# A change to a kernel

A Trainium2 kernel in raw Bass. Each change is traced through the code before it is run; then its result is given, and at the end why.

## The inputs

From the reference program:

~~~python
kernel_name = 'mk_cond_seq_d2_seqx_r8_b1f871'
~~~

The reference program's inputs, by name, type and shape:

~~~text
x: float32 [2, 512, 128]
cond_1024: float32 [2, 128]
L0_cond_norm1_w: float32 [128]
L0_cond_film1_w: float32 [128, 256]
L0_cond_film1_b: float32 [256]
L0_cond_q_w: float32 [128, 128]
L0_cond_q_b: float32 [128]
L0_cond_k_w: float32 [128, 128]
L0_cond_k_b: float32 [128]
L0_cond_v_w: float32 [128, 128]
L0_cond_v_b: float32 [128]
L0_cond_proj_w: float32 [128, 128]
L0_cond_proj_b: float32 [128]
L0_cond_norm2_w: float32 [128]
L0_cond_film2_w: float32 [128, 256]
L0_cond_film2_b: float32 [256]
L0_cond_mlp_w1: float32 [128, 512]
L0_cond_mlp_b1: float32 [512]
L0_cond_mlp_w2: float32 [512, 128]
L0_cond_mlp_b2: float32 [128]
L1_cond_W_ada: float32 [128, 128]
L1_cond_b_ada: float32 [128]
L1_cond_ln1_g: float32 [128]
L1_cond_ln1_b: float32 [128]
L1_cond_Wqkv: float32 [3072, 128]
L1_cond_qn_g: float32 [64]
L1_cond_qn_b: float32 [64]
L1_cond_kn_g: float32 [64]
L1_cond_kn_b: float32 [64]
L1_cond_Wout: float32 [128, 1024]
L1_cond_mlp_g: float32 [128]
L1_cond_mlp_b: float32 [128]
L1_cond_Wgate: float32 [8, 128]
L1_cond_fc1s: float32 [8, 512, 128]
L1_cond_b1s: float32 [8, 512]
L1_cond_fc2s: float32 [8, 128, 512]
L1_cond_b2s: float32 [8, 128]
~~~

## The kernel

This version passes the check below. Parts that the changes do not touch are left out, as marked.

~~~python
from contextlib import ExitStack
import concourse.bass as bass
from concourse import mybir
P = 128
F32 = mybir.dt.float32
F32R = mybir.dt.float32r
BF16 = mybir.dt.bfloat16
I32 = mybir.dt.int32
ALU = mybir.AluOpType
ACT = mybir.ActivationFunctionType
AX = mybir.AxisListType.X
BYTES = {F32: 4, F32R: 4, BF16: 2, I32: 4}
# ... lines 13 to 19 left out
def wait(eng, semaphore, value):
    if isinstance(value, int) and value <= 0:
        return
    eng.wait_ge(semaphore, value)
def spread(ap, shape):
    return ap.unsqueeze(len(shape) - 1).to_broadcast(shape)
def film_attention_then_expert_choice(
# ... lines 27 to 30 left out
    B, N, D = x.shape
    TOK = B * N
    TC = TOK // P
    NC = N // P
    HD = qn_g.shape[0]
    H = Wqkv.shape[0] // 3 // HD
    WC = Wqkv.shape[0] // P
    KC = H * HD // P
    HID = mlp_w1.shape[1]
    HC = HID // P
    E, DD, _ = fc1s.shape
    CAP = TOK // E
# ... lines 43 to 49 stand in the diff
    CANDS = (1 << DIGIT) - 1
    DIGITS = BITS // DIGIT
    NOWHERE = 255.0
    assert D == P and CAP == P and B == 2 and NC == 4 and HD == 64 and HC == DC == 4 and E == 8
    ctx = ExitStack()
    with ctx:
# ... lines 56 to 65 left out
        def sem(name):
            return ctx.enter_context(nc.semaphore(name))
        pair0 = ctx.enter_context(nc.psum_tensor("pair0", [P, 2, 512], F32))
        bank = [pair0[:, 0, :], pair0[:, 1, :]]
        bank += [ctx.enter_context(nc.psum_tensor(f"bank{i}", [P, 512], F32)) for i in range(2, 4)]
        pair4 = ctx.enter_context(nc.psum_tensor("pair4", [P, 2, 512], F32))
        bank += [pair4[:, 0, :], pair4[:, 1, :]]
        pair = ctx.enter_context(nc.psum_tensor("pair", [P, 2, 512], F32))
        bank += [pair[:, 0, :], pair[:, 1, :]]
        keep = Area((nc.sbuf_base + 31) // 32 * 32)
        ident = keep("ident", [P, P])
        ones_bf = keep("ones_bf", [P, P], BF16)
        before_bf = keep("before_bf", [P, P], BF16)
        iota_row = keep("iota_row", [P, P])
# ... lines 80 to 85 stand in the diff
        cols = keep("cols", [P, NROWS])
        affine = keep("affine", [P, 3, 2, B])
        silu = keep("silu", [P, 3, B])
        x_att = keep("x_att", [P, TC, D])
        wout_T = keep("wout_T", [P, KC, D])
        wgate_T = keep("wgate_T", [P, E])
        table_call = keep("table_call", [P, 2])
        centre = keep("centre", [P, TC])
        sumsq = keep("sumsq", [P, TC])
        meansq = keep("meansq", [P, TC])
        rstd = keep("rstd", [P, TC])
# ... lines 97 to 137 left out
        loop = Area(max(early.at, experts.at))
        w_start = loop.at
        w_hi = loop("w_hi", [P, H, 2 * HD + D], F32R)
        w_lo = loop("w_lo", [P, H, 2 * HD + D], F32R)
        loop2_start = loop.at
        qk_sq = loop("qk_sq", [P, NC, 2, HD])
        qk_ss = loop("qk_ss", [P, NC, 2])
        qk_ms = loop("qk_ms", [P, NC, 2])
# ... lines 146 to 161 stand in the diff
        onehot_T = moe("onehot_T", [P, E, TOK], F32R)
        tn = moe2("tn", [P, TC, D])
        tn_hi = moe2("tn_hi", [P, TC, D], F32R)
        tn_lo = moe2("tn_lo", [P, TC, D], F32R)
# ... lines 166 to 194 left out
        early_in, late_in, film1_in, film2_in, wada_in, x_loaded, qkv_in, bcast_in, mlp_in, wqkv_in, wout_in, fc_in = (
            sem(n) for n in ("early_in", "late_in", "film1_in", "film2_in", "wada_in", "x_loaded", "qkv_in", "bcast_in", "mlp_in",
                             "wqkv_in", "wout_in", "fc_in"))
        proj_in = sem("proj_in")
        consts = sem("consts")
        act_step, dve_step, pool_step = sem("act_step"), sem("dve_step"), sem("pool_step")
        cols_T, cols_ready, cond_exp, silu_ready, film1_done, ada_done, affine_ready = (
            sem(n) for n in ("cols_T", "cols_ready", "cond_exp", "silu_ready", "film1_done",
                             "ada_done", "affine_ready"))
        norm_in, norm_sq, norm_ss, norm_rstd, norm_done, norm_T, h_act, h_dve, h_split = (
            sem(n) for n in ("norm_in", "norm_sq", "norm_ss", "norm_rstd", "norm_done", "norm_T",
                             "h_act", "h_dve", "h_split"))
        xpb_ready, xmb_ready = sem("xpb_ready"), sem("xmb_ready")
        qkv0_done, q0_ready, k0_ready, v0_ready = (
            sem(n) for n in ("qkv0_done", "q0_ready", "k0_ready", "v0_ready"))
        s0_done, max0_done, exp0_done, p0_ready, pT0_done, pT0_copied, o0_done, o0_copied, proj0_done, mid_ready = (
            sem(n) for n in ("s0_done", "max0_done", "exp0_done", "p0_ready", "pT0_done", "pT0_copied",
                             "o0_done", "o0_copied", "proj0_done", "mid_ready"))
        u0_done, gelu0_done, y0_done = sem("u0_done"), sem("gelu0_done"), sem("y0_done")
        wT_done, wT_copied, w_split = (sem(n) for n in ("wT_done", "wT_copied", "w_split"))
        centring_ready, centre_ready = sem("centring_ready"), sem("centre_ready")
        qkv_done, sq_done, ss_done, rstd_done, normed, v_taken, v_placed = (
            sem(n) for n in ("qkv_done", "sq_done", "ss_done", "rstd_done", "normed", "v_taken", "v_placed"))
        kqT_done, kq_affine, highs_done, lows_done, q_hi_moved, split_done, o_normed = (
            sem(n) for n in ("kqT_done", "kq_affine", "highs_done", "lows_done", "q_hi_moved", "split_done",
# ... lines 220 to 227 stand in the diff
        tn_means, tn_ss, tn_scale, tn_done, tn_high, tn_diff, tn_split = (
            sem(n) for n in ("tn_means", "tn_ss", "tn_scale", "tn_done", "tn_high", "tn_diff", "tn_split"))
        digit_step, cmp_done, count_done = sem("digit_step"), sem("cmp_done"), sem("count_done")
        masks_ready, ranks_done, taken_ready, slots_done, slots_ready, hots_done, gate_split = (
            sem(n) for n in ("masks_ready", "ranks_done", "taken_ready", "slots_done", "slots_ready",
                             "hots_done", "gate_split"))
        fcT_done, fcT_copied = sem("fcT_done"), sem("fcT_copied")
        xg_done, xg_ready, wslot_done, wslot_ready, hotT_done, hotT_copied = (
            sem(n) for n in ("xg_done", "xg_ready", "wslot_done", "wslot_ready", "hotT_done",
                             "hotT_copied"))
        w_rows_done, w_rows_copied = sem("w_rows_done"), sem("w_rows_copied")
        sum_copied, sumT_done = sem("sum_copied"), sem("sumT_done")
        fc1_done, gelu_done, fc2_done, y_ready, sum_done, final_ready, stored = (
            sem(n) for n in ("fc1_done", "gelu_done", "fc2_done", "y_ready", "sum_done", "final_ready",
                             "stored"))
        def banks_of(p):
            return {1: pair0, 3: pair4}.get(p, pair) if isinstance(p, int) else pair
        def in_banks(p):
# ... lines 246 to 272 stand in the diff
        def weight_bank(n):
            return bank[7] if n < QK_BANKS + WOUT_BANKS else bank[5 + n % 2]
        def weight_part(t, n):
            if n < QK_BANKS:
                kind, h0 = (1, 0)[n * 4 // KC], n * 8 % H
                return t[:, h0:h0 + 8, kind * HD:kind * HD + HD]
            m = n - QK_BANKS - WOUT_BANKS
            h0 = m // 2 * 8
            return t[:, h0:h0 + 8, 2 * HD:2 * HD + D].rearrange("p (k t) d -> p t k d", t=2)[:, m % 2, :, :]
        def weight_psum(n):
            return weight_bank(n)[:, :].rearrange("p (h d) -> p h d", d=HD if n < QK_BANKS else D)
# ... lines 284 to 301 left out
        def _(sp):
# ... lines 303 to 319 left out
            sp.wait_ge(qkv_done, 1)
# ... lines 321 to 324 left out
            sp.dma_start(b2_all[:, :, :], b2s.unsqueeze(0).to_broadcast([P, E, D])).then_inc(fc_in, 16)
            for half in range(2):
                sp.wait_ge(final_ready, half + 1)
                sp.dma_start(out[half].rearrange("(c p) d -> p c d", p=P),
                             final[:, half * NC:half * NC + NC, :]).then_inc(stored, 16)
            sp.wait_ge(stored, 32)
        @block.gpsimd
        def _(pool):
            steps = [0]
            def link(ins):
                steps[0] += 1
                ins.then_inc(pool_step, 1)
                pool.wait_ge(pool_step, steps[0])
            link(pool.memset(ident[:, :], 0.0))
            pool.affine_select(out=ident[:, :], in_=ident[:, :], compare_op=ALU.not_equal, fill=1.0, base=0,
                               pattern=[[-1, P]], channel_multiplier=1).then_inc(consts, 1)
            pool.memset(minus_half[:, :], -0.5).then_inc(consts, 1)
            link(pool.memset(ones_bf[:, :], 1.0))
# ... lines 343 to 345 left out
                      allow_small_or_imprecise_dtypes=True).then_inc(consts, 1)
            pool.wait_ge(consts, 4)
            link(pool.memset(centring[:, :], 0.0))
            link(pool.memset(centring[0:HD, 0:HD], -1.0 / HD))
# ... lines 350 to 357 stand in the diff
                link(pool.tensor_scalar(meansq[:, at], sumsq[:, at], 1.0 / D, eps, ALU.mult, ALU.add))
                pool.tensor_tensor(rstd[:, at], meansq[:, at], minus_half[:, at], ALU.pow).then_inc(norm_rstd, 1)
            norm_scale(0, 0, EPS0)
            norm_scale(0, 1, EPS0)
            pool.wait_ge(x_loaded, 16)
            pool.wait_ge(bcast_in, 48)
# ... lines 364 to 369 stand in the diff
                at = slice(b * NC, b * NC + NC)
                pool.wait_ge(norm_done, 3 + b)
                pool.tensor_tensor(x_mid[:, at, :], x_mid[:, at, :],
                                   mb0[:, :].unsqueeze(1).to_broadcast([P, NC, D]), ALU.add).then_inc(xmb_ready, 1)
            norm_scale(2, 0, EPS1)
            def piece_scale(p, lows_before):
                wait(pool, ss_done, p + 1)
                wait(pool, normed, p)
                wait(pool, lows_done, 2 * lows_before)
# ... lines 379 to 400 stand in the diff
            pool.wait_ge(centre_ready, 1)
            pool.tensor_tensor(xn[:, at, :], x_att[:, at, :], spread(centre[:, at], [P, NC, D]), ALU.add)\
# ... lines 403 to 412 stand in the diff
            pool.tensor_tensor(shift[:, :], centre[:, :], rstd[:, :], ALU.mult).then_inc(tn_scale, 1)
        @block.scalar
        def _(act):
# ... lines 416 to 424 left out
            act.activation(silu[:, 0, :], cols[:, 0:B], ACT.Exp, scale=-1.0).then_inc(cond_exp, 1)
            def into_h(k):
# ... lines 427 to 429 left out
                act.activation(h_T[:, 0:N], bank[1][:, :], ACT.Identity, bias=affine[:, k, 1, 0:1],
                               scale=affine[:, k, 0, 0:1]).then_inc(h_act, 1)
# ... lines 432 to 436 left out
            def turned0(g):
                act.wait_ge(pT0_done, g + 1)
                wait(act, o0_done, g - 1)
                act.activation(pT0[:, g % 2, :, :].rearrange("p c n -> p (c n)"), bank[3 + g % 2][:, :],
                               ACT.Copy).then_inc(pT0_copied, 1)
            def copy_weights(n):
                act.wait_ge(wT_done, n + 1)
                if n < QK_BANKS or n >= QK_BANKS + WOUT_BANKS:
                    act.activation(weight_part(w_hi, n), weight_psum(n), ACT.Copy).then_inc(wT_copied, 1)
                else:
                    m = n - QK_BANKS
                    act.activation(wout_T[:, 4 * m:4 * m + 4, :].rearrange("p c d -> p (c d)"),
                                   weight_bank(n)[:, :], ACT.Copy).then_inc(wT_copied, 1)
            for g in range(TC):
                act.wait_ge(max0_done, g + 1)
                wait(act, pT0_done, g - 1)
                act.activation(p0[:, g % 2, :], bank[1 + g % 2][:, :], ACT.Exp, bias=soft0[:, g, 0:1],
                               accum_out=soft0[:, g, 1:2]).then_inc(exp0_done, 1)
# ... lines 455 to 469 left out
            def gelu0(n):
                b, c = n // HC, n % HC
                act.wait_ge(u0_done, n + 1)
                act.activation(u0[:, c, b * N:b * N + N], bank[3 + n % 2][:, :], ACT.Gelu,
                               bias=col("mlp_b1", c)).then_inc(gelu0_done, 1)
# ... lines 475 to 479 left out
            act.activation(wgate_T[:, :], bank[6][:, 0:E], ACT.Copy).then_inc(wT_copied, 1)
# ... lines 481 to 484 left out
            act.wait_ge(norm_T, 5)
            for half in range(2):
                act.activation(h_T[:, half * (N // 2):(half + 1) * (N // 2)],
# ... lines 488 to 579 stand in the diff
                    act.activation(tn_sq[:, t, :], x_att[:, t, :], ACT.Identity, scale=-1.0 / D,
                                   accum_out=centre[:, t:t + 1]).then_inc(tn_means, 1)
                if b == 0:
                    act.wait_ge(xaT_done, 1)
                    act.activation(xa_T[:, 0:N], bank[6], ACT.Copy).then_inc(xaT_act, 1)
            act.wait_ge(logits_sub, 1)
            act.activation(gate_x[:, :, :], gate_x[:, :, :], ACT.Exp).then_inc(gate_exp, 1)
            act.activation(table_call[:, 1:2], minus_half[:, 0:1], ACT.Gelu_apprx_tanh)
            act.wait_ge(tn_means, TC)
            for t in range(TC):
                act.activation(tn_sq[:, t, :], x_att[:, t, :], ACT.Square, bias=centre[:, t:t + 1],
                               accum_out=sumsq[:, t:t + 1]).then_inc(tn_ss, 1)
            def copy_experts(n):
                act.wait_ge(fcT_done, n + 1)
                dst = fc1_T[:, n, :] if n < E else fc2_T[:, n - E, :, :].rearrange("p c d -> p (c d)")
                act.activation(dst, bank[1 + n % 4][:, :], ACT.Copy).then_inc(fcT_copied, 1)
# ... lines 596 to 601 left out
            for half in range(2):
                at = slice(half * NC, half * NC + NC)
                act.wait_ge(tn_done, NC * (half + 1))
                act.activation(tn_hi[:, at, :], tn[:, at, :], ACT.Copy).then_inc(tn_high, 1)
# ... lines 606 to 635 left out
            act.activation(sum_T[:, 0:N], bank[7], ACT.Copy).then_inc(sum_copied, 1)
        @block.vector
        def _(dve):
            steps = [0]
            def link(ins):
                steps[0] += 1
                ins.then_inc(dve_step, 1)
                dve.wait_ge(dve_step, steps[0])
            def sum_squares(k, b):
                dve.wait_ge(norm_sq, 2 * k + b + 1)
                at = slice(b * NC, b * NC + NC)
                dve.tensor_reduce(sumsq[:, at], sq0[:, at, :], AX, ALU.add).then_inc(norm_ss, 1)
# ... lines 648 to 652 left out
            def into_h(k):
                dve.wait_ge(norm_T, 2 * k + 2)
                dve.tensor_scalar(h_T[:, N:TOK], bank[2][:, :], affine[:, k, 0, 1:2], affine[:, k, 1, 1:2],
                                  ALU.mult, ALU.add).then_inc(h_dve, 1)
# ... lines 657 to 663 left out
            dve.tensor_tensor(silu[:, 2, :], silu[:, 1, :], cols[:, 0:B], ALU.mult).then_inc(silu_ready, 1)
# ... lines 665 to 689 left out
            for b in range(B):
                dve.wait_ge(qkv0_done, 3 * b + 1)
                dve.tensor_scalar(qT0[:, b * N:b * N + N], bank[3 + b][:, :], col("q_b"), float(D) ** -0.5,
                                  ALU.add, ALU.mult).then_inc(q0_ready, 1)
                dve.wait_ge(qkv0_done, 3 * b + 3)
                dve.tensor_tensor(v0[:, b * NC:b * NC + NC, :],
                                  bank[(7, 0)[b]][:, :].rearrange("p (c d) -> p c d", d=D),
                                  vb0[:, :].unsqueeze(1).to_broadcast([P, NC, D]), ALU.add).then_inc(v0_ready, 1)
            def attended0(b):
                dve.wait_ge(o0_done, NC * (b + 1))
                dve.tensor_copy(oT0[:, b * N:b * N + N], bank[5 + b][:, :]).then_inc(o0_copied, 1)
            def batch_out0(b):
                dve.wait_ge(proj0_done, b + 1)
                dve.wait_ge(xpb_ready, 1)
# ... lines 704 to 761 left out
            for half in range(2):
                dve.wait_ge(h_act, 3 + half)
                split_h(half * (N // 2), (half + 1) * (N // 2))
            def piece_ss(p):
                wait(dve, sq_done, p + 1)
                dve.tensor_reduce(qk_ss[:, :, :], qk_sq[:, :, :, :], AX, ALU.add).then_inc(sq_summed, 1)
                wait(dve, sq_summed, p + 1)
                wait(dve, rstd_done, p)
                dve.tensor_scalar(qk_ms[:, :, :], qk_ss[:, :, :], 1.0 / HD, EPS1, ALU.mult, ALU.add)\
                   .then_inc(ss_done, 1)
            def piece_norm(p, p_in):
                wait(dve, rstd_done, p + 1)
                wait(dve, v_taken, p + 1)
                wait(dve, kqT_done, p - 1)
                dve.tensor_tensor(qk_n[:, p_in % 2, :, :, :],
                                  in_banks(p)[:, :, 0:2 * HD].rearrange("p c (t d) -> p c t d", d=HD),
# ... lines 778 to 836 stand in the diff
            piece_norm(0, 0)
            block_out(1)
            dve.tensor_scalar(centre[:, NC:TC], centre[:, NC:TC], 1.0 / D, None, ALU.mult).then_inc(centre_ready, 1)
            piece_norm(1, 1)
            piece_high(0, 0)
            lows_here(0)
            sum_squares(2, 1)
            piece_high(1, 1)
            scaled(2, 1, xn)
            lows_here(1)
            for half in range(2):
                dve.wait_ge(h_act, 5 + half)
                split_h(N + half * (N // 2), N + (half + 1) * (N // 2))
            piece_ss(2)
# ... lines 851 to 862 stand in the diff
                dve.memset(cand[:, c, :], start).then_inc(digit_step, 1)
            dve.memset(thr[:, :], 0).then_inc(digit_step, 1)
            dve.wait_ge(xaT_done, 2)
            dve.tensor_copy(xa_T[:, N:TOK], bank[6]).then_inc(xaT_dve, 1)
            logits = bank[7][:, 0:TC * E].rearrange("p (c e) -> p c e", e=E)
            dve.wait_ge(logits_done, 1)
            link(dve.tensor_reduce(gate_m[:, 0, :], logits, AX, ALU.max))
# ... lines 870 to 878 left out
            def settle(n, slot):
# ... lines 880 to 887 left out
                dve.tensor_scalar(next_offset[:, :, :], offset[:, slot, :, :], 1.0 / (1 << DIGIT), None,
                                  ALU.mult).then_inc(digit_step, 1)
                dve.tensor_scalar(offset[:, 1 - slot, :, :], offset[:, slot, :, :], 1.0 / (1 << DIGIT), None,
                                  ALU.mult).then_inc(digit_step, 1)
# ... lines 892 to 896 left out
                dve.scalar_tensor_tensor(out=hit[:, :, :], in0=counts, scalar=CAP - 0.5,
                                         in1=offset[:, slot, 0:1, :].to_broadcast([P, CANDS, E]),
                                         op0=ALU.is_ge, op1=ALU.mult).then_inc(digit_step, 1)
# ... lines 900 to 924 left out
            dve.tensor_tensor(taken[:, :, :], rank[:, :, :], above[:, :, :], ALU.add).then_inc(taken_ready, 1)
# ... lines 926 to 932 left out
            dve.tensor_scalar(slot_of[:, :, :], slot_of[:, :, :], NOWHERE, None, ALU.add).then_inc(slots_ready, 1)
# ... lines 934 to 940 left out
            def join_weights(q):
                at = 256 + E * E // 2 * q
                dve.wait_ge(wslot_done, q + 1)
                dve.tensor_reduce(w_slot[:, E // 2 * q:E // 2 * (q + 1)],
                                  bank[0][:, at:at + E // 2 * (E + 2)].rearrange("p (e k) -> p e k", k=E + 2)[:, :, 0:2],
                                  AX, ALU.add).then_inc(wslot_ready, 1)
# ... lines 947 to 968 left out
        def _(pe):
            def turn4(dst, srcs):
                for n, s in enumerate(srcs):
                    last = pe.transpose(dst[:, n * P:n * P + P], s, ident[:, :])
                return last
# ... lines 974 to 1122 left out
            pe.transpose(bank[6][:, 0:E], wgate[:, :], ident[0:E, 0:E]).then_inc(wT_done, 1)
# ... lines 1124 to 1130 left out
            def project(p, p_in, head):
                if not (isinstance(p, int) and p in (1, 3)):
                    wait(pe, normed, p)
                    wait(pe, v_taken, p)
                for c in range(2):
                    at = (p_in // 2 % 2 * NC + p_in % 2 * 2 + c) * P
                    for n, (h_part, w_part) in enumerate(((h_hi, w_hi), (h_hi, w_lo), (h_lo, w_hi))):
                        last = pe.matmul(banks_of(p)[:, c, :], h_part[:, at:at + P],
                                         w_part[:, bass.ds(head, 2), :].rearrange("p h w -> p (h w)"),
                                         start=(n == 0), stop=(n == 2))
                last.then_inc(qkv_done, 1)
# ... lines 1142 to 1197 stand in the diff
            keep_busy(6)
            turn_norm(2, 1)
# ... lines 1200 to 1218 stand in the diff
                    pe.wait_ge(xaT_act, 1)
                turn4(bank[6], [x_att[:, b * NC + c, :] for c in range(NC)]).then_inc(xaT_done, 1)
            def logits(b):
                pe.wait_ge((xaT_act, xaT_dve)[b], 1)
# ... lines 1223 to 1231 left out
            def turn_experts(n):
# ... lines 1233 to 1235 left out
                turn4(bank[1 + n % 4], src).then_inc(fcT_done, 1)
# ... lines 1237 to 1375 left out
~~~

## The check

Each version is built for the chip and then run in the instruction-level simulator with its race detector on. The run must end, and the outputs must be finite and agree with the reference within bounds. A version can fail by a data race, a semaphore race, a deadlock, NaN or inf, wrong values, a read of memory that it has not written, or a refusal by the build. The simulator fills memory that was never written with NaN and refuses most reads of bytes that still belong to an earlier tile.

## Change 1, to the kernel above

~~~diff
--- before.py
+++ after.py
@@ -43,7 +43,9 @@
     DC = DD // P
     UNITS = H * B
     PER = 4
-    STEPS = UNITS // PER
+    PAIRS = 3
+    RUN = 2 * PAIRS * B
+    assert UNITS % RUN == 2 * PER
     EPS0, EPS1 = 1e-6, 1e-5
     BITS = 30
     DIGIT = 3
@@ -80,6 +82,7 @@
         minus_half = keep("minus_half", [P, TC])
         centring = keep("centring", [P, P])
         minus_ident = keep("minus_ident", [P, P], F32R)
+        ident_r = keep("ident_r", [P, P], F32R)
         shift = keep("shift", [P, TC])
         early_rows = keep("early_rows", [EARLY, P])
         late_rows = keep("late_rows", [NROWS - EARLY, P])
@@ -146,16 +149,17 @@
         qk_rstd = loop("qk_rstd", [P, NC, 2])
         qk_n = loop("qk_n", [P, 2, NC, 2, HD])
         v_new = loop("v_new", [P, 2, NC, D])
-        v_s = loop("v_s", [P, PER, NC, D])
+        v_s = loop("v_s", [P, 2 * PAIRS, NC, D + 1])
         kq32 = loop("kq32", [P, 2, N // 2])
-        q_s = loop("q_s", [P, 2, 2, N], F32R)
-        k_s = loop("k_s", [P, 2, 2, N], F32R)
-        k_low = loop("k_low", [P, 2, 2, N], F32R)
-        negmax = loop("negmax", [P, 4])
-        probs = loop("probs", [P, 2, N])
-        probs_T = loop("probs_T", [P, 2, NC, P])
-        row_sum = loop("row_sum", [P, 2, NC])
+        kq_second = loop("kq_second", [P, 2, N // 2])
+        q_s = loop("q_s", [P, PAIRS, 2, N], F32R)
+        k_s = loop("k_s", [P, PAIRS, 2, N], F32R)
+        k_low = loop("k_low", [P, PAIRS, 2, N], F32R)
+        q_shift = loop("q_shift", [P, PAIRS, 2, N], F32R)
+        negmax = loop("negmax", [P, NC], F32R)
+        probs_T = loop("probs_T", [P, 2, N])
         o_rec = loop("o_rec", [P, NC])
+        assert loop.at <= nc.sbuf_top
         moe = Area(loop2_start)
         moe2 = Area(w_start)
         onehot = moe("onehot", [P, TC, E, CAP], F32R)
@@ -220,8 +224,10 @@
                              "o_normed"))
         o_rec_done = sem("o_rec_done")
         sq_summed = sem("sq_summed")
-        scores_done, max_done, exp_done, probsT_done, probs_copied, pv_done = (
-            sem(n) for n in ("scores_done", "max_done", "exp_done", "probsT_done", "probs_copied", "pv_done"))
+        s_done, max_done, shift_done, shift_copied, st_done, exp_done, pv_done, q_beside = (
+            sem(n) for n in ("s_done", "max_done", "shift_done", "shift_copied", "st_done", "exp_done", "pv_done",
+                             "q_beside"))
+        tiles_ready = sem("tiles_ready")
         xaT_done, xaT_act, xaT_dve, logits_done, logits_sub, gate_exp, gate_ready = (
             sem(n) for n in ("xaT_done", "xaT_act", "xaT_dve", "logits_done", "logits_sub", "gate_exp",
                              "gate_ready"))
@@ -246,27 +252,25 @@
             return banks_of(p)[:, :, :].rearrange("p a (c w) -> p (a c) w", c=2)
         def piece_at(t, p_in, lo=0, hi=P):
             half = p_in % 2 * (N // 2)
-            return t[lo:hi, p_in // 2 % 2, :, half:half + N // 2]
+            return t[lo:hi, p_in // 2 % PAIRS, :, half:half + N // 2]
         def kq_from(p):
-            return probs[:, 0, :].rearrange("p (h n) -> p h n", h=2) if isinstance(p, int) and p == 1 else kq32[:, :, :]
-        def group_unused(p, p_in):
-            return 4 * (p - 2) if p_in % 2 == 0 else 4 * (p - 3)
-        OPENING = dict(turn={(0, 3): 2, (1, 0): 3, (2, 0): 4, (3, 0): 5},
-                       project={(0, 3): 4, (1, 3): 5, (2, 3): 6, (3, 3): 7},
-                       enter={(1, 0): 4, (2, 0): 5, (3, 0): 6},
-                       affine={(1, 0): 2, (1, 1): 3, (2, 1): 4, (3, 1): 5},
-                       place={(0, 3): 2, (1, 3): 3, (2, 3): 4, (3, 3): 5},
-                       total={(1, 0): 4, (2, 0): 5, (3, 0): 6},
-                       norm={(0, 1): 3, (1, 2): 4, (2, 2): 5, (3, 2): 6},
-                       high={(1, 0): 2, (1, 1): 3, (2, 1): 4, (3, 1): 5},
-                       low={(1, 2): 2, (1, 3): 3, (2, 3): 4, (3, 3): 5})
-        def due(step, opening, u, j, c, chunk, ahead):
-            if opening:
-                p = OPENING[step].get((j, c))
-                return () if p is None else ((p, p),)
-            return ((u + ahead, j + ahead),) if c == chunk else ()
+            return kq_second[:, :, :] if isinstance(p, int) and p == 1 else kq32[:, :, :]
+        def turn_bank(p):
+            return bank[3] if isinstance(p, int) and p < 2 else bank[1]
+        def pair_free(p, p_in):
+            return 4 * (p - 4) if p_in % 2 == 0 else 4 * (p - 5)
+        def due(u, lo, hi):
+            return not isinstance(u, int) or lo <= u <= hi
+        def every_time(eng, time):
+            for u in range(PER):
+                time(u, u, 0)
+            with eng.Fori(0, UNITS // RUN) as m:
+                for r in range(PER, PER + RUN):
+                    time(m * RUN + r, r, m * (RUN // PER) + r // PER)
+            for u in range(UNITS - PER, UNITS + 2):
+                time(u, u, u // PER)
         def attended(b):
-            return UNITS - (B - 1 - b) * PER // B
+            return 2 * (UNITS - (B - 1 - b) * PER // B)
         QK_BANKS, WOUT_BANKS, V_BANKS = 2 * KC // 4, KC // 4, H // 4
         W_BANKS = QK_BANKS + WOUT_BANKS + V_BANKS
         SPLITS = QK_BANKS + V_BANKS
@@ -350,8 +354,8 @@
             link(pool.memset(centring[HD:P, HD:P], -1.0 / HD))
             pool.tensor_tensor(centring[:, :], centring[:, :], ident[:, :], ALU.add).then_inc(centring_ready, 1)
             pool.wait_ge(centring_ready, 1)
-            link(pool.memset(k_low[HD:P, :, :, :].bitcast(F32), 0.0))
             link(pool.tensor_scalar(minus_ident[:, :], ident[:, :], -1.0, None, ALU.mult))
+            link(pool.tensor_copy(ident_r[:, :], ident[:, :]))
             def norm_scale(k, b, eps):
                 pool.wait_ge(norm_ss, 2 * k + b + 1)
                 at = slice(b * NC, b * NC + NC)
@@ -364,6 +368,11 @@
             pool.wait_ge(norm_done, 2)
             bias = lambda t: t[:, :].unsqueeze(1).to_broadcast([P, TC, D])
             pool.tensor_tensor(x_in[:, :, :], x_in[:, :, :], bias(pb0), ALU.add).then_inc(xpb_ready, 1)
+            pool.wait_ge(xpb_ready, 1)
+            link(pool.memset(k_low[HD:P, :, :, :].bitcast(F32), 0.0))
+            link(pool.memset(k_low[HD:HD + 1, :, :, :].bitcast(F32), 1.0))
+            link(pool.memset(q_shift[HD:P, :, :, :].bitcast(F32), 0.0))
+            pool.memset(v_s[:, :, :, D:D + 1], 1.0).then_inc(tiles_ready, 1)
             norm_scale(1, 0, EPS0)
             norm_scale(1, 1, EPS0)
             for b in range(B):
@@ -379,22 +388,20 @@
                 pool.tensor_tensor(qk_rstd[:, :, :].rearrange("p c t -> p (c t)"),
                                    qk_ms[:, :, :].rearrange("p c t -> p (c t)"),
                                    minus_half[:, 0:2 * NC], ALU.pow).then_inc(rstd_done, 1)
-            def piece_low(p, p_in, scales_before):
+            def piece_low(p, p_in):
                 wait(pool, highs_done, p + 1)
-                wait(pool, rstd_done, scales_before)
-                wait(pool, scores_done, group_unused(p, p_in))
+                wait(pool, rstd_done, p + 1)
+                wait(pool, st_done, pair_free(p, p_in))
                 for lo, dst in ((HD, q_s), (0, k_low)):
                     hi = lo + HD
                     pool.tensor_tensor(piece_at(dst, p_in, lo, hi), kq32[lo:hi, :, :],
                                        piece_at(k_s, p_in, lo, hi).bitcast(F32), ALU.subtract)\
                         .then_inc(lows_done, 1)
-            def body(i, last=False):
-                for j in range(PER):
-                    u = i * PER + j
-                    if not (last and j >= PER - 3):
-                        piece_scale(u + 3, u + 2)
-                    if not (last and j >= PER - 2):
-                        piece_low(u + 2, j + 2, UNITS if last else u + 4)
+            def time(u, r, i):
+                if due(u, 0, UNITS - 3):
+                    piece_low(u + 2, r + 2)
+                if due(u, 0, UNITS - 4):
+                    piece_scale(u + 3, u + 3)
             piece_scale(0, 0)
             piece_scale(1, 0)
             at = slice(NC, TC)
@@ -403,10 +410,7 @@
                 .then_inc(norm_in, 1)
             norm_scale(2, 1, EPS1)
             piece_scale(2, 2)
-            body(0)
-            with pool.Fori(1, STEPS - 1) as i:
-                body(i)
-            body(STEPS - 1, last=True)
+            every_time(pool, time)
             pool.wait_ge(tn_ss, TC)
             link(pool.tensor_scalar(meansq[:, :], sumsq[:, :], 1.0 / D, EPS1, ALU.mult, ALU.add))
             link(pool.tensor_tensor(rstd[:, :], meansq[:, :], minus_half[:, :], ALU.pow))
@@ -488,92 +492,98 @@
                                bank[1][:, half * (N // 2):(half + 1) * (N // 2)], ACT.Identity,
                                bias=affine[:, 2, 1, 0:1], scale=affine[:, 2, 0, 0:1]).then_inc(h_act, 1)
             act.activation(table_call[:, 0:1], minus_half[:, 0:1], ACT.Exp)
-            def piece_in(p, p_in):
+            def piece_square(p):
                 wait(act, qkv_done, p + 1)
                 wait(act, sq_summed, p)
-                qkv = in_banks(p)
-                act.activation(qk_sq[:, :, :, :].rearrange("p c t d -> p c (t d)"), qkv[:, :, 0:2 * HD],
+                act.activation(qk_sq[:, :, :, :].rearrange("p c t d -> p c (t d)"), in_banks(p)[:, :, 0:2 * HD],
                                ACT.Square).then_inc(sq_done, 1)
+            def piece_v(p, p_in):
+                wait(act, qkv_done, p + 1)
                 wait(act, v_placed, p - 1)
-                act.activation(v_new[:, p_in % 2, :, :], qkv[:, :, 2 * HD:2 * HD + D], ACT.Copy)\
+                act.activation(v_new[:, p_in % 2, :, :], in_banks(p)[:, :, 2 * HD:2 * HD + D], ACT.Copy)\
                    .then_inc(v_taken, 1)
             def piece_place(p, p_in):
                 wait(act, v_taken, p + 1)
-                wait(act, pv_done, 4 * p - 8)
-                heads, chunks = p_in // 2 % 2 * 2, p_in % 2 * 2
-                act.activation(v_s[:, heads:heads + 2, chunks:chunks + 2, :],
+                wait(act, pv_done, pair_free(p, p_in))
+                heads, chunks = p_in // 2 % PAIRS * 2, p_in % 2 * 2
+                act.activation(v_s[:, heads:heads + 2, chunks:chunks + 2, 0:D],
                                v_new[:, p_in % 2, :, :].rearrange("p (c h) d -> p h c d", h=2), ACT.Copy)\
                    .then_inc(v_placed, 1)
             def piece_affine(p):
                 wait(act, kqT_done, p + 1)
                 if not (isinstance(p, int) and p == 1):
                     wait(act, lows_done, 2 * p)
-                act.activation(kq_from(p).rearrange("p h n -> p (h n)"), bank[5][:, :], ACT.Identity,
+                act.activation(kq_from(p).rearrange("p h n -> p (h n)"), turn_bank(p)[:, :], ACT.Identity,
                                bias=col("kq_b"), scale=col("kq_g")).then_inc(kq_affine, 1)
-            def q_high(p):
-                act.wait_ge(highs_done, p + 1)
-                act.activation(piece_at(q_s, p, 0, HD), piece_at(k_s, p, HD, P).bitcast(F32), ACT.Copy)\
+            def q_high(p, p_in):
+                wait(act, highs_done, p + 1)
+                act.activation(piece_at(q_s, p_in, 0, HD), piece_at(k_s, p_in, HD, P).bitcast(F32), ACT.Copy)\
                    .then_inc(q_hi_moved, 1)
-            def k_low_beside(p):
+            def q_high_beside(p, p_in):
+                wait(act, q_hi_moved, p + 1)
+                wait(act, st_done, pair_free(p, p_in))
+                act.activation(piece_at(q_shift, p_in, 0, HD), piece_at(q_s, p_in, 0, HD).bitcast(F32), ACT.Copy)\
+                   .then_inc(q_beside, 1)
+            def k_high_beside(p):
                 act.wait_ge(lows_done, 2 * p + 2)
                 act.wait_ge(q_hi_moved, p + 1)
                 act.activation(piece_at(k_s, p, HD, P), piece_at(k_s, p, 0, HD).bitcast(F32), ACT.Copy)\
                    .then_inc(split_done, 1)
-            def chunk_exp(g, u, c, j):
-                wait(act, max_done, g + 1)
-                if c == 0:
-                    wait(act, o_rec_done, u - 1)
-                wait(act, probsT_done, g - 1)
-                act.activation(probs[:, c % 2, :], bank[c % 2][:, :], ACT.Exp, bias=negmax[:, c:c + 1],
-                               accum_out=row_sum[:, j % 2, c:c + 1]).then_inc(exp_done, 1)
-            def copy_probs(g, c):
-                wait(act, probsT_done, g + 1)
-                wait(act, pv_done, g - 1)
-                act.activation(probs_T[:, c % 2, :, :].rearrange("p c n -> p (c n)"), bank[2 + c % 2][:, :],
-                               ACT.Copy).then_inc(probs_copied, 1)
-            def body(i, first=False, last=False):
-                for j in range(PER):
-                    u = i * PER + j
-                    start = first and j == 0
-                    for c in range(NC):
-                        g = u * NC + c
-                        if not (last and j >= PER - 3):
-                            for p, p_in in due("enter", first, u, j, c, 0, 3):
-                                piece_in(p, p_in)
-                        if not (last and j >= PER - 2):
-                            for p, _ in due("affine", first, u, j, c, 1, 2):
-                                piece_affine(p)
-                        if not (start and c < 2):
-                            copy_probs(g - 2, c)
-                        chunk_exp(g, u, c, j)
-                        if not (last and j >= PER - 2):
-                            for p, p_in in due("place", first, u, j, c, 3, 2):
-                                piece_place(p, p_in)
-            piece_in(0, 0)
-            piece_in(1, 1)
+            def keys_exp(u, k):
+                wait(act, st_done, 4 * u + k + 1)
+                wait(act, pv_done, 4 * u + k - 1)
+                act.activation(probs_T[:, k % 2, :], bank[2 + k % 2][:, :], ACT.Exp).then_inc(exp_done, 1)
+            def copy_shift(u, r):
+                wait(act, shift_done, u + 1)
+                act.activation(q_shift[HD:HD + 1, r // 2 % PAIRS, r % 2, :], bank[1][HD:HD + 1, :], ACT.Copy)\
+                   .then_inc(shift_copied, 1)
+            def time(u, r, i):
+                if due(u, 1, UNITS - 4):
+                    piece_square(u + 3)
+                if due(u, 0, UNITS - 3):
+                    piece_affine(u + 2)
+                if due(u, 1, UNITS - 4):
+                    piece_v(u + 3, r + 3)
+                if due(u, 1, UNITS):
+                    keys_exp(u - 1, 0)
+                    keys_exp(u - 1, 1)
+                if due(u, 0, UNITS - 3):
+                    q_high(u + 2, r + 2)
+                if due(u, 1, UNITS):
+                    keys_exp(u - 1, 2)
+                if due(u, 0, UNITS - 3):
+                    piece_place(u + 2, r + 2)
+                    q_high_beside(u + 2, r + 2)
+                if due(u, 1, UNITS):
+                    keys_exp(u - 1, 3)
+                if due(u, 0, UNITS - 1):
+                    copy_shift(u, r)
+            act.wait_ge(tiles_ready, 1)
+            piece_square(0)
+            piece_v(0, 0)
+            piece_square(1)
+            piece_v(1, 1)
             piece_place(0, 0)
             piece_place(1, 1)
             piece_affine(0)
-            q_high(0)
+            q_high(0, 0)
             piece_affine(1)
             act.wait_ge(norm_in, 2)
             square(xn, 1)
-            k_low_beside(0)
-            q_high(1)
+            k_high_beside(0)
+            q_high(1, 1)
             act.wait_ge(norm_T, 6)
             for half in range(2):
                 at = half * (N // 2)
                 act.activation(h_T[:, N + at:N + at + N // 2], bank[2][:, at:at + N // 2], ACT.Identity,
                                bias=affine[:, 2, 1, 1:2], scale=affine[:, 2, 0, 1:2]).then_inc(h_act, 1)
-            k_low_beside(1)
-            piece_in(2, 2)
-            piece_in(3, 3)
-            body(0, first=True)
-            with act.Fori(1, STEPS - 1) as i:
-                body(i)
-            body(STEPS - 1, last=True)
-            copy_probs(UNITS * NC - 2, 0)
-            copy_probs(UNITS * NC - 1, 1)
+            k_high_beside(1)
+            for p in (2, 3):
+                piece_square(p)
+                piece_v(p, p)
+            q_high_beside(0, 0)
+            q_high_beside(1, 1)
+            every_time(act, time)
             for b in range(B):
                 act.wait_ge(o_normed, attended(b))
                 for t in range(b * NC, b * NC + NC):
@@ -778,59 +788,54 @@
                                   spread(qk_rstd[:, :, :], [P, NC, 2, HD]), ALU.mult).then_inc(normed, 1)
             def piece_high(p, p_in):
                 wait(dve, kq_affine, p + 1)
-                wait(dve, scores_done, group_unused(p, p_in))
+                wait(dve, st_done, pair_free(p, p_in))
                 dve.tensor_copy(piece_at(k_s, p_in), kq_from(p)).then_inc(highs_done, 1)
-                wait(dve, highs_done, p + 1)
-                if isinstance(p, int) and p < 2:
-                    return
-                dve.tensor_copy(piece_at(q_s, p_in, 0, HD), piece_at(k_s, p_in, HD, P).bitcast(F32))\
-                   .then_inc(q_hi_moved, 1)
-            def piece_low(p, p_in):
+            def k_high_beside(p, p_in):
                 wait(dve, lows_done, 2 * p + 2)
                 wait(dve, q_hi_moved, p + 1)
                 dve.tensor_copy(piece_at(k_s, p_in, HD, P), piece_at(k_s, p_in, 0, HD).bitcast(F32))\
                    .then_inc(split_done, 1)
             def lows_here(p):
+                wait(dve, highs_done, p + 1)
                 for lo, dst in ((HD, q_s), (0, k_low)):
                     hi = lo + HD
                     dve.tensor_tensor(piece_at(dst, p, lo, hi), kq_from(p)[lo:hi, :, :],
                                       piece_at(k_s, p, lo, hi).bitcast(F32), ALU.subtract).then_inc(lows_done, 1)
-            def chunk_max(g, s):
-                wait(dve, scores_done, g + 1)
-                dve.tensor_reduce(negmax[:, s:s + 1], bank[s % 2][:, :], AX, ALU.max, negate=True)\
-                   .then_inc(max_done, 1)
-            def unit_out(u, slot, b):
-                o = bank[4][:, :].rearrange("p (c d) -> p c d", d=D)
+            def row_max(u, c):
+                wait(dve, s_done, 4 * u + c + 1)
+                if c == 0:
+                    wait(dve, shift_done, u)
+                dve.tensor_reduce(negmax[:, c:c + 1], bank[0][:, :], AX, ALU.max, negate=True).then_inc(max_done, 1)
+            def unit_out(u, r):
+                sums = pair4[:, :, 0:2 * (D + 1)].rearrange("p b (t w) -> p b t w", w=D + 1)[:, :, :, D:D + 1]
                 wait(dve, pv_done, 4 * u + 4)
-                dve.reciprocal(o_rec[:, :], row_sum[:, slot, :]).then_inc(o_rec_done, 1)
+                dve.reciprocal(o_rec[:, :].rearrange("p (b t w) -> p b t w", b=2, w=1), sums).then_inc(o_rec_done, 1)
                 wait(dve, o_rec_done, u + 1)
-                wait(dve, o_normed, u)
+                wait(dve, o_normed, 2 * u)
                 for c in range(NC):
-                    at = x_att[:, b * NC + c, :]
-                    last = dve.scalar_tensor_tensor(out=at, in0=o[:, c, :], scalar=o_rec[:, c:c + 1], in1=at,
-                                                    op0=ALU.mult, op1=ALU.add)
-                last.then_inc(o_normed, 1)
-            def body(i, first=False, last=False):
-                for j in range(PER):
-                    u = i * PER + j
-                    start = first and j == 0
-                    for c in range(NC):
-                        g = u * NC + c
-                        if c == 3 and not start:
-                            unit_out(u - 1, (j + 1) % 2, (j + 3) // 2 % 2)
-                        chunk_max(g, c)
-                        if not (last and j >= PER - 2):
-                            for p, p_in in due("high", first, u, j, c, 1, 2):
-                                piece_high(p, p_in)
-                        if not (last and j >= PER - 3):
-                            for p, _ in due("total", first, u, j, c, 0, 3):
-                                piece_ss(p)
-                        if not (last and j >= PER - 3):
-                            for p, p_in in due("norm", first, u, j, c, 2, 3):
-                                piece_norm(p, p_in)
-                        if not (last and j >= PER - 2):
-                            for p, p_in in due("low", first, u, j, c, 3, 2):
-                                piece_low(p, p_in)
+                    at = x_att[:, r // 2 % B * NC + c, :]
+                    last = dve.scalar_tensor_tensor(out=at, in0=pair4[:, c // 2, c % 2 * (D + 1):c % 2 * (D + 1) + D],
+                                                    scalar=o_rec[:, c:c + 1], in1=at, op0=ALU.mult, op1=ALU.add)
+                    if c % 2:
+                        last.then_inc(o_normed, 1)
+            def time(u, r, i):
+                if due(u, 0, UNITS - 1):
+                    row_max(u, 0)
+                if due(u, 0, UNITS - 3):
+                    piece_high(u + 2, r + 2)
+                if due(u, 2, UNITS + 1):
+                    unit_out(u - 2, r - 2)
+                if due(u, 0, UNITS - 1):
+                    row_max(u, 1)
+                if due(u, 1, UNITS - 4):
+                    piece_ss(u + 3)
+                if due(u, 0, UNITS - 1):
+                    row_max(u, 2)
+                    row_max(u, 3)
+                if due(u, 0, UNITS - 3):
+                    k_high_beside(u + 2, r + 2)
+                if due(u, 0, UNITS - 4):
+                    piece_norm(u + 3, r + 3)
             piece_ss(0)
             dve.wait_ge(ss_done, 1)
             piece_ss(1)
@@ -851,12 +856,8 @@
             dve.wait_ge(ss_done, 3)
             piece_ss(3)
             piece_norm(2, 2)
-            body(0, first=True)
-            with dve.Fori(1, STEPS - 1) as i:
-                body(i)
-            body(STEPS - 1, last=True)
-            unit_out(UNITS - 1, 1, B - 1)
-            dve.wait_ge(o_normed, UNITS)
+            every_time(dve, time)
+            dve.wait_ge(o_normed, 2 * UNITS)
             for c in range(CANDS):
                 start = (c + 1) << (BITS - DIGIT)
                 dve.memset(offset[:, 0, c, :], float(start)).then_inc(digit_step, 1)
@@ -1142,56 +1143,80 @@
             def turn_piece(p, p_in):
                 wait(pe, normed, p + 1)
                 wait(pe, kq_affine, p)
-                turn4(bank[5], [qk_n[:, p_in % 2, 2 * c + h, :, :].rearrange("p t d -> p (t d)")
-                                for h in range(2) for c in range(2)]).then_inc(kqT_done, 1)
-            def scores(g, u, c, j):
+                wait(pe, shift_copied, p - 2)
+                turn4(turn_bank(p), [qk_n[:, p_in % 2, 2 * c + h, :, :].rearrange("p t d -> p (t d)")
+                                     for h in range(2) for c in range(2)]).then_inc(kqT_done, 1)
+            def scores(u, r, c):
                 if c == 0:
-                    wait(pe, split_done, u + 2 - j % 2)
-                wait(pe, exp_done, g - 1)
-                at, slot, h = slice(c * P, c * P + P), j // 2, j % 2
-                pe.matmul(bank[c % 2][:, :], q_s[:, slot, h, at], k_s[:, slot, h, :], start=True, stop=False)
-                pe.matmul(bank[c % 2][:, :], q_s[:, slot, h, at], k_low[:, slot, h, :],
-                          start=False, stop=True).then_inc(scores_done, 1)
-            def turn_probs(g, c):
-                wait(pe, exp_done, g + 1)
-                wait(pe, probs_copied, g - 1)
-                turn4(bank[2 + c % 2], [probs[:, c % 2, k * P:k * P + P] for k in range(NC)])\
-                    .then_inc(probsT_done, 1)
-            def mix(g, u, c, slot):
-                wait(pe, probs_copied, g + 1)
-                if c == 0:
-                    wait(pe, v_placed, u + 2 - slot % 2)
-                    wait(pe, o_normed, u)
-                for k in range(NC):
-                    last = pe.matmul(bank[4][:, c * D:c * D + D], probs_T[:, c % 2, k, :],
-                                     v_s[:, slot, k, :], start=(k == 0), stop=(k == NC - 1))
+                    wait(pe, split_done, u + 2 - r % 2)
+                wait(pe, max_done, 4 * u + c)
+                pair_at, h = r // 2 % PAIRS, r % 2
+                pe.matmul(bank[0][:, :], q_s[:, pair_at, h, c * P:c * P + P], k_s[:, pair_at, h, :],
+                          start=True, stop=True).then_inc(s_done, 1)
+            def shifts(u, r):
+                wait(pe, max_done, 4 * u + 4)
+                wait(pe, kq_affine, (u + 3) if due(u, 0, UNITS - 3) else UNITS)
+                for c in range(NC):
+                    last = pe.matmul(bank[1][:, c * P:c * P + P], negmax[:, c:c + 1].to_broadcast([P, P]),
+                                     ident_r[:, :], start=True, stop=True)
+                last.then_inc(shift_done, 1)
+            def scores_T(u, r, k):
+                pair_at, h, at = r // 2 % PAIRS, r % 2, slice(k * P, k * P + P)
+                wait(pe, exp_done, 4 * u + k - 1)
+                pe.matmul(bank[2 + k % 2][:, :], k_s[:, pair_at, h, at], q_s[:, pair_at, h, :], start=True, stop=False)
+                if k == 0:
+                    wait(pe, q_beside, u + 2 - r % 2)
+                    wait(pe, shift_copied, u + 1)
+                pe.matmul(bank[2 + k % 2][:, :], k_low[:, pair_at, h, at], q_shift[:, pair_at, h, :],
+                          start=False, stop=True).then_inc(st_done, 1)
+            def mix(u, r, k):
+                wait(pe, exp_done, 4 * u + k + 1)
+                if k == 0:
+                    wait(pe, v_placed, u + 2 - r % 2)
+                for c in range(NC):
+                    if k == 0 and c % 2 == 0:
+                        wait(pe, o_normed, 2 * u - 1 + c // 2)
+                    last = pe.matmul(pair4[:, c // 2, c % 2 * (D + 1):(c % 2 + 1) * (D + 1)],
+                                     probs_T[:, k % 2, c * P:c * P + P], v_s[:, r % (2 * PAIRS), k, :],
+                                     start=(k == 0 and c % 2 == 0), stop=(k == NC - 1 and c % 2 == 1),
+                                     skip_group_check=True)
                 last.then_inc(pv_done, 1)
-            def body(i, first=False, last=False):
-                for j in range(PER):
-                    u = i * PER + j
-                    for c in range(NC):
-                        g = u * NC + c
-                        scores(g, u, c, j)
-                        if first and j == 0 and c == 3:
-                            pe.wait_ge(normed, 4)
-                        if not (last and j >= PER - 2):
-                            for p, p_in in due("turn", first, u, j, c, 0, 2):
-                                turn_piece(p, p_in)
-                        if not (first and j == 0 and c < 2):
-                            turn_probs(g - 2, c % 2)
-                        if not last:
-                            for p, p_in in due("project", first, u, j, c, 3, 4):
-                                project(p, p_in, p // PER * 2 if first else 2 * i + 2)
-                        if not (first and j == 0 and c < 3):
-                            back = u if c == 3 else u - 1
-                            mix(g - 3, back, (c + 1) % NC, j if c == 3 else (j - 1) % PER)
+            def time(u, r, i):
+                live, back = due(u, 0, UNITS - 1), due(u, 1, UNITS)
+                if due(u, 0, UNITS - 3):
+                    turn_piece(u + 2, r + 2)
+                if live:
+                    scores(u, r, 0)
+                if due(u, 2, UNITS + 1):
+                    mix(u - 2, r - 2, 3)
+                if back:
+                    scores_T(u - 1, r - 1, 0)
+                    scores_T(u - 1, r - 1, 1)
+                if live:
+                    scores(u, r, 1)
+                if back:
+                    mix(u - 1, r - 1, 0)
+                    scores_T(u - 1, r - 1, 2)
+                    mix(u - 1, r - 1, 1)
+                if live:
+                    scores(u, r, 2)
+                if back:
+                    scores_T(u - 1, r - 1, 3)
+                if live:
+                    scores(u, r, 3)
+                if due(u, 0, UNITS - 5):
+                    project(u + 4, r + 4, 2 * i + 2)
+                if live:
+                    shifts(u, r)
+                if back:
+                    mix(u - 1, r - 1, 2)
             project(0, 0, 0)
             pe.wait_ge(h_split, 2)
             project(1, 1, 0)
             down0(1, range(NC // 2, NC))
             def keep_busy(times):
                 for _ in range(times):
-                    turn4(bank[3], [ident[:, :]] * 4)
+                    turn4(bank[5], [ident[:, :]] * 4)
             turn_piece(0, 0)
             keep_busy(3)
             turn_piece(1, 1)
@@ -1200,19 +1225,10 @@
             keep_busy(2)
             pe.wait_ge(h_split, 3)
             project(2, 2, 0)
-            pe.wait_ge(kq_affine, 2)
             pe.wait_ge(h_split, 4)
             project(3, 3, 0)
-            body(0, first=True)
-            with pe.Fori(1, STEPS - 1) as i:
-                body(i)
-            body(STEPS - 1, last=True)
-            G = UNITS * NC
-            turn_probs(G - 2, 0)
-            mix(G - 3, UNITS - 1, 1, PER - 1)
-            turn_probs(G - 1, 1)
-            mix(G - 2, UNITS - 1, 2, PER - 1)
-            mix(G - 1, UNITS - 1, 3, PER - 1)
+            pe.wait_ge(tiles_ready, 1)
+            every_time(pe, time)
             def turn_tokens(b):
                 pe.wait_ge(o_normed, attended(b))
                 if b:
~~~

### Trace

**Step 1, the hunks.**
- Constants: `PAIRS = 3`, `RUN = 12`, an assertion on `UNITS`.
- SBUF: `ident_r`, `kq_second`, `q_shift` are new. `v_s` becomes six slots of `D + 1`, q/k tiles take three pair slots, `negmax` is F32R, `probs_T` is `[P, 2, N]`; `probs` and `row_sum` go.
- Semaphores: `s_done`, `shift_done`, `shift_copied`, `st_done`, `q_beside`, `tiles_ready`.
- Helpers: `turn_bank`, `pair_free`, `every_time`, doubled `attended`.
- Pool: constant memsets move and grow; `piece_low`, `time`.
- ACT: square and V split, `q_high_beside`, `keys_exp`, `copy_shift`.
- DVE: `row_max` from bank 0, `unit_out` from `pair4`.
- PE: `scores`, `shifts`, `scores_T`, `mix`; `keep_busy` moves to bank 5; the `kq_affine` 2 wait goes.

**Step 2, trip indices.** Weight layout suggests H=16, so UNITS=32 and 32 % 12 = 8, as asserted. The prologue runs u=0..3, the loop runs u=4..15 and 16..27, the tail runs 28..33. Slots use `r`, congruent to u modulo 12, hence also for `// 2 % 3`, `% 6` and the batch `// 2 % 2`. Projection at u=16 has m=1, r=4, i=4, head 10; piece 20 needs 20//4*2 = 10. At u=27 it issues piece 31, the limit `UNITS - 5`.

**Step 3, the algebra.** `k_s` holds k-high twice and `q_s` holds q-high and q-low. The second product gives k-low times q-high, plus row 64: 1.0 times the shift. `shifts` computes out[m,n] = sum over k of negmax[k]·ident[k,n] = negmax[n], so row 64 holds the shift of each query. Rounding it to F32R changes numerator and denominator alike, so it cancels. `row_max` leaves out k-low, a small term, and exp stays near or below 1.

**Step 4, reuse of the pair slots.** Piece 8 takes slot 1, last used by units 2 and 3. `pair_free` gives 4*(8-4)=16, the `st_done` count after unit 3. Piece 9 gives 4*(9-5)=16. Row-max scores of those units precede on PE, where matmuls complete in order. `v_s` waits for the same count of `pv_done`. `q_high` has no such wait, but `highs_done` comes from a `piece_high` that had it. `k_high_beside` overwrites rows 64..127 after `lows_done` and `q_hi_moved`, which cover both readers.

**Step 5, bank 0 and negmax.** `scores(u,c)` waits for `max_done` 4u+c, so the previous row has been read. At u=0 the bank held piece 1; `project(2)` already waited for `normed` 2 and `v_taken` 2. Does `row_max(u,0)` overwrite `negmax` under `shifts(u-1)`? It waits for `shift_done` u.

**Step 6, bank 1.** At time u it goes turn(u+2), affine, shifts(u), copy. `shifts` waits for `kq_affine` u+3. The next turn, p=u+3, waits for `shift_copied` u+1. In the tail no turn stands between shifts(29) and shifts(30); `scores_T(29,...,0)` at time 30 waits for `shift_copied` 30 earlier on PE.

**Step 7, banks 2 and 3 and `probs_T`.** Index j=4u+k waits for `exp_done` j-1, exactly the reader of j-2. `keys_exp` waits for `pv_done` j-1, the `mix` of j-2. Bank 3 also holds turns 0 and 1; `turn_piece(2)` waits for `kq_affine` 2 before any `scores_T`. For bank 2, `project(3)` waits for `h_split` 4, after its last h read.

**Step 8, `pair4`.** Two 129-column outputs take 1032 of 2048 bytes in a bank. c=0,k=0 clears the bank's bits; c=1,k=0 has no start and overwrites where bits are clear, as the Trainium skill's PSUM page says for disjoint columns. Later k accumulate. Piece 3 stood here: `project(4)` at time 0 waits for `normed` 4 and `v_taken` 4, ahead of mix(0) at time 1. For u=5, c=0 waits for `o_normed` 9, the first half of unit 4, and c=2 for 10. The reciprocal reads both banks before either half, so no reader is left. Overwriting `o_rec` is ordered too: `pv_done` for unit u implies `o_normed` 2u.

**Step 9, removed and moved waits.** Could `project(3)` overwrite bank 5 without `kq_affine` 2? Turns 0 and 1 now use bank 3, and `keep_busy` in bank 5 has no reader. The old code wrote both bank 5 (turn) and bank 3 (`keep_busy`) at this place after the same `normed` 1, so the swap reaches no bank earlier. `kq_second` is written by affine 1 and read by high and low 1 only.

**Step 10, constants.** The k_low one-row memset follows a linked zero fill. `q_shift` rows 65..127 are zeroed, row 64 comes from `copy_shift`, rows 0..63 from `q_high_beside`. The `v_s` ones column is outside `0:D`. ACT and PE both wait for `tiles_ready`, which follows linked pool work, `ident_r` included.

**Step 11, can the queues block?** Take u=5. PE's project(9) waits for `normed` 9, the last DVE item of time 5 (piece 8). That needs row_max(5,3), whose scores precede project; `q_hi_moved` 8, behind keys_exp(4,0) and (4,1), whose scores_T precede; `v_taken` 9, earlier on ACT; and the pool's scale 8 after low 7. mix(4,0) needs unit_out(3), fed by mix(3,3) earlier in time 5. None depends on shifts(5). At time 0, project(4) similarly needs norm(3), served by pool scale 3. At time 32, mix(31,0) needs unit_out(30), fed by mix(30,3) before it; time 33 finishes unit 31.

**Step 12, finish and legality.** Batch 0 ends with unit 29: 60 increments, equal to `attended(0)`. Batch 1 ends at 64. ACT reads PSUM row 64 and writes row 64 in SBUF; the reciprocal's sums have four values on each side. The step-0 stationary operand keeps partitions in dim 0; the Trainium skill does not forbid a zero free step.

**Step 13, space.** q/k tiles grow 24576 bytes, `v_s` 4192 and `kq_second` 2048; dropping `probs` frees 4096. The total cannot be formed, since allocations are left out, as are later users of aliased `moe` tiles. The new assertion tests the limit.

**Step 14, weighing.** No printed line gives a fault. The riskiest new access is the shift path through bank 1, closed by `wait(pe, shift_copied, p - 2)` and the `kq_affine` wait in `shifts`. Remaining doubt lies in unseen space and aliasing, and in the builder's view of the broadcast F32R weight. The forecast is a pass.

Verdict before the run: it passes the check (chance of passing: 76 in 100).

### Result

The version passed the check. It also gave the right result on a Trainium2 chip.

## Why change 1 passed

A near version failed with a data race:

~~~text
RaceCondition: Single-core race (core 0)
READ(k_s_119) without proper synchronization with prior op WRITE(k_s_119) which is DVE instruction #88, but this READ is only synchronized with DVE instructions through #85.
Prior Instruction I-1801 : DVE TensorCopy wait:S[kq_affine]>=1 out=[dt.float32r@k_s_119_set:[[3072, 128], [512, 2], [1, 256]]] in=[dt.float32@kq32_116_set:[[512, 128], [1, 512]]]  update:S[highs_done]++1
[cut]
~~~

From that version to this one:

~~~diff
--- before.py
+++ after.py
@@ -797,4 +797,5 @@
                    .then_inc(split_done, 1)
             def lows_here(p):
+                wait(dve, highs_done, p + 1)
                 for lo, dst in ((HD, q_s), (0, k_low)):
                     hi = lo + HD
~~~

The change takes `wait(dve, highs_done, p + 1)` out of `piece_high` and puts it at the head of `lows_here`. In the opening, `piece_high(0, 0)` writes `k_s` and `lows_here(0)` follows with nothing between them. Its first subtraction reads `k_s` back on the same engine. The moved wait keeps that read behind the completed copy.

The near version lacks only this line. Its message names the prior write, a DVE TensorCopy into `k_s` with `wait:S[kq_affine]>=1` and `update:S[highs_done]++1`, which matches `piece_high(0, 0)`. It says the read is synchronized with DVE only through #85, while the write is #88. The reader is not named; it is likely the first `tensor_tensor` of `lows_here(0)`. The rule comes from the message and from the Trainium skill's VectorE page: the DRAIN does not make a same-engine read-after-write safe, and a semaphore does.

For later pieces, Pool's `piece_low` and ACT's `q_high` each wait for `highs_done` `p + 1`. DVE's `k_high_beside` waits for `lows_done`, which Pool raises after that wait. Those paths therefore need no wait inside `piece_high`.

The trace in hindsight. The forecast was right, but no step examined the wait that the near version shows to be decisive. Step 9, on removed and moved waits, treats `kq_affine` 2 and says who writes `kq_second`; it never lists the `highs_done` wait that left `piece_high` and reappears in `lows_here`. Steps 5 to 8 and 11 close the other main reuse risks, and their counts hold when recounted. No step is stated falsely. Step 2 rests on an inferred H=16, and step 13 on left-out allocations. The pass settles the doubts of steps 12 and 13: space, aliasing, and the broadcast F32R operand; the chip run also gave the right result.

To carry over. When a raw Bass change moves a same-engine wait out of a producer helper, list every call of that producer and find, for each DVE read of the written bytes, the wait that still precedes it, including straight-line opening code outside the loop.
